# A change to a kernel

A Trainium2 kernel in raw Bass. Each change is traced through the code before it is run; then its result is given, and at the end why.

## The inputs

From the reference program:

~~~python
kernel_name = 'mk_macaron_d1_jaxref_r8_615368'
_drawn_inputs = setup_inputs
def setup_inputs(seed: int=0):
    np.random.seed(seed)
    _w = jnp.asarray
    def _L0_attn_setup():
        import jax, jax.numpy as jnp
        import numpy as np
        EPS = 1e-05
        NUM_HEADS = 16
        FEATURE_DIM = 16
        CHUNK = 64
        def _phi(x):
            f = x.shape[-1]
            return (x[..., :, None] * x[..., None, :]).reshape(*x.shape[:-1], f * f)
        key = jax.random.key(seed)
        ks = jax.random.split(key, 5)
        b, l, d = (4, 256, 128)
        h, f = (NUM_HEADS, FEATURE_DIM)
        hd = d // h
        scale = 0.02
        return {'hidden_states': jax.random.normal(ks[0], (b, l, d), jnp.float32), 'Wq': jax.random.normal(ks[1], (d, h * f), jnp.float32) * scale, 'Wk': jax.random.normal(ks[2], (d, h * f), jnp.float32) * scale, 'Wv': jax.random.normal(ks[3], (d, h * hd), jnp.float32) * scale, 'Wo': jax.random.normal(ks[4], (h * hd, d), jnp.float32) * scale}
    _L0_attn_in = _L0_attn_setup()
    def _L0_ffn_setup():
        import jax, jax.numpy as jnp
        import numpy as np
        K = 2
        CAP_FACTOR = 1.25
        key = jax.random.key(seed)
        ks = jax.random.split(key, 6)
        B, T, C, H, E = (8, 256, 128, 512, 8)
        return {'x': jax.random.normal(ks[0], (B, T, C), dtype=jnp.float32), 'Wr': jax.random.normal(ks[1], (C, E), dtype=jnp.float32) * 0.02, 'W1': jax.random.normal(ks[2], (E, C, H), dtype=jnp.float32) * 0.02, 'b1': jax.random.normal(ks[3], (E, H), dtype=jnp.float32) * 0.02, 'W2': jax.random.normal(ks[4], (E, H, C), dtype=jnp.float32) * 0.02, 'b2': jax.random.normal(ks[5], (E, C), dtype=jnp.float32) * 0.02}
    _L0_ffn_in = _L0_ffn_setup()
    _d = {'L0_attn_hidden_states': _L0_attn_in['hidden_states'], 'L0_attn_Wq': _L0_attn_in['Wq'], 'L0_attn_Wk': _L0_attn_in['Wk'], 'L0_attn_Wv': _L0_attn_in['Wv'], 'L0_attn_Wo': _L0_attn_in['Wo'], 'L0_ffn_Wr': _L0_ffn_in['Wr'], 'L0_ffn_W1': _L0_ffn_in['W1'], 'L0_ffn_b1': _L0_ffn_in['b1'], 'L0_ffn_W2': _L0_ffn_in['W2'], 'L0_ffn_b2': _L0_ffn_in['b2']}
    _x0 = _d['L0_attn_hidden_states']
    _d['L0_attn_hidden_states'] = jax.random.normal(jax.random.fold_in(jax.random.key(seed), 1), (8, 256, 128), dtype=_x0.dtype)
    del _x0
    return _d
def setup_inputs(seed=0):
    import zlib
    import numpy as np
    out = dict(_drawn_inputs(seed))
    spreads = {}
    factors = {'L0_attn_Wq': 6.404,
     'L0_attn_Wk': 6.228,
     'L0_attn_Wv': 4.762,
     'L0_attn_Wo': 4.704,
     'L0_ffn_Wr': 4.659,
     'L0_ffn_W1': 5.232,
     'L0_ffn_b1': 8.0,
     'L0_ffn_W2': 4.298,
     'L0_ffn_b2': 8.0}
    for name, (base, spread) in spreads.items():
        noise = np.random.default_rng([zlib.crc32(name.encode()), seed]).standard_normal(out[name].shape)
        drawn = base * np.exp(spread * noise) if base else spread * noise
        out[name] = jnp.asarray(drawn.astype(out[name].dtype))
    for name, factor in factors.items():
        out[name] = (out[name] * factor).astype(out[name].dtype)
    return out
~~~

## The kernel

This version passes the check below. Parts that the changes do not touch are left out, as marked.

~~~python
import concourse.bass as bass
from concourse import mybir
from contextlib import ExitStack
P = 128
B, T, C = 8, 256, 128
E, HID, K_TOP = 8, 512, 2
CAP = int(T / E * 1.25)
HEADS, F, HD = 16, 16, C // 16
TT = T // P
NT = B * TT
GB = 4
NG = B // GB
GT = GB * TT
SLOTS = E * CAP
KT = 3
SP_ = KT * P
GS = GB * CAP
HC = HID // P
NP = B // 2
PT = 2 * T
PTT = 2 * TT
LN_RING = 4
VW = 32
W1_RING = 7
WARM_UP = 64
LN_EPS = 1e-5
DEN_EPS = 1e-5
BIG = 1e30
HEAD_ORDER = [0, 2, 4, 6, 1, 3, 5, 7, 8, 10, 12, 14, 9, 11, 13, 15]
HALF = HEADS // 2
ROWS = 4 * F
LOADS = 6
A_RING = 6
ON_SCALAR = {("dph", 0, 0), ("dph", 0, 1), ("dph", 1, 0), ("dph", 1, 1), ("dpl", 0, 0), ("dpl", 1, 0),
             ("ot", 1, 0), ("v", 1), ("v", 2), ("v", 3), ("v", 6), ("v", 7),
             ("xe", 0), ("xe", 1), ("xe", 3), ("xe", 4), ("xe", 5)}
SPLIT_BEHIND = {("ln1", 0, 1): 1, ("c1", 0, 0): 2, ("ps", 0, 0): 3, ("up", 0, 0, 0): 1, ("up", 0, 0, 1): 1}
MISC = ("bt", "xt", "lg", "ps", "ot", "pw", "dph", "dpl", "yt", "cb", "qk", "v", "ox", "oT", "wo")
def weave(main, *sides):
    behind = [[] for _ in main]
    for start, every, stages in sides:
        for j, stage in enumerate(stages):
            behind[min(int(start + j * every), len(main) - 1)].append(stage)
    out = []
    for entry, extra in zip(main, behind):
        out += entry + extra
    return out
def stage_order():
    def norm(which, pair):
        return [("ln1", which, pair), ("lnx", which, pair), ("ln2", which, pair)]
    def choose(l, g):
        return [("lg", l, g, 1), ("c1", l, g), ("c2", l, g), ("ps", l, g)]
    def spread(l, g):
        return [("sm", l, g), ("pw", l, g)] + [("ot", l, g, i) for i in range(GB)]
    def dispatch(l, g):
        return [(kind, l, g, i) for i in range(GB) for kind in ("dph", "dpl")]
    def combine(l, g):
        cb = [("cb", l, g, i) for i in range(GB)]
        if (l, g) == (1, NG - 1):
            return [("yt", l, g, 1), ("yt", l, g, 2), ("yl", l, g, 1), ("yt", l, g, 3), ("ca", l, g),
                    ("yl", l, g, 2), ("yl", l, g, 3)] + cb
        return [("yt", l, g, 1), ("yt", l, g, 2), ("yl", l, g, 1), ("yl", l, g, 2)] + cb
    def weigh(l, g):
        return [("yt", l, g, 0), ("yl", l, g, 0)]
    def heads(p):
        return [("qk", p, w, c) for w in range(2) for c in range(2)]
    def experts(l, g):
        main = [[("up", l, g, 0)]]
        for e in range(E):
            if e + 1 < E:
                main.append([("up", l, g, e + 1)])
            main.append([("down", l, g, e)])
        return main
    order = [("ln1", 0, 0), ("ln1", 0, 1), ("lnx", 0, 0), ("ln2", 0, 0), ("xt", 0, 0), ("lnx", 0, 1), ("ln2", 0, 1),
        ("lg", 0, 0, 0), ("warm", 16, 0),
             ("xt", 0, 1), ("bt",)]
    c, d = choose(0, 0), dispatch(0, 0)
    order += c[:3] + [("warm", 30, 1), c[3], ("warm", 8, 2)] + weave([[x] for x in d], (4, 1, norm(0, 2)))
    order += weave(experts(0, 0), (.5, .5, norm(0, 3)), (0, 1, [("xt", 0, 2), ("lg", 0, 1, 0)]), (3.5, 1, [("xt", 0, 3)]),
                   (4.5, 1, choose(0, 1)), (4.5, 2, [("ex", 0, 0), ("ex", 0, 1), ("sq", 0)]),
                   (11, 1, spread(0, 0)[:1]), (8, 1, dispatch(0, 1)), (12, 1, spread(0, 0)[1:4]),
                   (22, 0, [("yt", 0, 0, 0), ("ot", 0, 0, 2), ("yl", 0, 0, 0), ("ot", 0, 0, 3)]))
    order += weave(experts(0, 1), (0, .5, combine(0, 0)), (2.5, 1, norm(1, 0)), (7.5, .5, [("xt", 1, 0)]), (8, .5, heads(0)),
                   (6.5, 2, spread(0, 1)[:1]), (12, 0, [("ld", 0)]), (10.5, .5, spread(0, 1)[1:]), (14, 1, weigh(0, 1)),
# ... lines 85 to 115 left out
def macaron_program(nc, x_in, wq_in, wk_in, wv_in, wo_in, wr_in, w1_in, b1_in, w2_in, b2_in, out):
    f32, f16, i32 = mybir.dt.float32, mybir.dt.float16, mybir.dt.int32
    ALU, ACT, AX = mybir.AluOpType, mybir.ActivationFunctionType, mybir.AxisListType
    ORDER = stage_order()
# ... lines 120 to 127 left out
    def before(stage, kind):
        return count_of[stage].get(kind, 0)
    ctx = ExitStack()
    with ctx:
        def sb(name, shape, dt=f32):
            return ctx.enter_context(nc.sbuf_tensor(name, shape, dt))
        def sem(name):
            return ctx.enter_context(nc.semaphore(name))
        x = sb("x", [P, NT, C])
        stats = sb("stats", [P, LN_RING, PTT, 6])
        meanvar = sb("meanvar", [P, LN_RING, PTT, 2])
        std = sb("std", [P, LN_RING, PTT])
        rstd = sb("rstd", [P, LN_RING, PTT])
        xn = sb("xn", [P, PTT, C])
        xf = sb("xf", [P, 2, 2, GT, C], f16)
        xa = sb("xa", [P, 2, 4, C], f16)
        xTf = sb("xTf", [P, 2, GT, P], f16)
        xTa = sb("xTa", [P, 2, 4, P], f16)
        lg = sb("lg", [P, GT, E])
        lmax = sb("lmax", [P, GT])
        ldiff = sb("ldiff", [P, 2, GT, E])
# ... lines 149 to 163 left out
        bias_rows = hid[0:E * HC + E, 1, 0, 0:P]
        yT = sb("yT", [P, 2, GB, SP_])
# ... lines 166 to 169 left out
        biasT = sb("biasT", [P, E * HC + E])
        wsm = sb("wsm", [P, 2, 8 + 3 * 256 - 128], f16)
        wo = sb("wo", [P, C])
# ... lines 173 to 175 left out
        wsml = amat[:, 0, :, :].rearrange("p h c -> p (h c)")[:, 0:648]
# ... lines 177 to 182 left out
        oT = sb("oT", [P, T])
        eps = sb("eps", [P, 1])
        warm = sb("warm", [P, 1])
        ident = sb("ident", [P, P])
# ... lines 187 to 193 left out
        psS = ctx.enter_context(nc.psum_tensor("psS", [P, 4, 512], f32))
        psY = ctx.enter_context(nc.psum_tensor("psY", [P, 2, 512], f32))
        psM = ctx.enter_context(nc.psum_tensor("psM", [P, 2, 512], f32))
        scr = nc.dram_tensor("qk_parts", [NP, 2, 2, 2, 2, P, T], f16, kind="Internal").ap()
        x_loaded = [sem(f"x_loaded{c}") for c in range(4)]
        wr_loaded, wqkv_loaded = sem("wr_loaded"), sem("wqkv_loaded")
        bias_loaded = sem("bias_loaded")
        w1_loaded = [sem(f"w1_loaded{c}") for c in range(E)]
        w2_loaded = [sem(f"w2_loaded{c}") for c in range(E)]
        wo_loaded = sem("wo_loaded")
        eps_made, ones_made, consts_made = sem("eps_made"), sem("ones_made"), sem("consts_made")
        zeros_made = sem("zeros_made")
        wsm_hi, wsm_split = sem("wsm_hi"), sem("wsm_split")
        w1_hi, w1_split = sem("w1_hi"), sem("w1_split")
        bank_ready = [sem(f"bank_ready{c}") for c in range(2)]
        bank_taken = [sem(f"bank_taken{c}") for c in range(2)]
        var_ready, std_ready, x_split = sem("var_ready"), sem("std_ready"), sem("x_split")
        diff_ready, exp_ready = sem("diff_ready"), sem("exp_ready")
        sel_ready, prob_split, oh_ready = sem("sel_ready"), sem("prob_split"), sem("oh_ready")
        h_ready, h_taken = sem("h_ready"), sem("h_taken")
        y_ready, y_taken = sem("y_ready"), sem("y_taken")
        yh_ready, yl_ready = sem("yh_ready"), sem("yl_ready")
        qk_hi = sem("qk_hi")
        qk_stored = [sem(f"qk_stored{c}") for c in range(4)]
        stack_loaded = [sem(f"stack_loaded{c}") for c in range(2)]
        s_ready, s_taken, a_ready = sem("s_ready"), sem("s_taken"), sem("a_ready")
        av_done, xy_taken = sem("av_done"), sem("xy_taken")
        dve_step, pool_step = sem("dve_step"), sem("pool_step")
        stored = sem("stored")
        units = [(l, g) for l in range(2) for g in range(NG)]
        def wait_ready(eng, stage):
            k = item[stage]
            eng.wait_ge(bank_ready[k % 2], k // 2 + 1)
        def wait_taken(eng, stage):
            k = item[stage]
            eng.wait_ge(bank_taken[k % 2], k // 2 + 1)
        def by_scalar(stage):
            return (stage[:2] if stage[0] in ("v", "xe") else stage[:3]) in ON_SCALAR
        def move(eng, dst, src):
            if eng is nc.scalar:
                return eng.activation(dst, src, ACT.Copy)
            return eng.tensor_copy(dst, src)
        def move_out(eng, s):
            kind, n = s[0], nth[s]
            if kind == "ot":
                _, l, g, i = s
                if l:
                    wait_ready(eng, ("cb", l - 1, g, GB - 1))
                wait_ready(eng, s)
                move(eng, ohT[:, parity(l, g), i, :, :].rearrange("p k t -> p (k t)"),
                     bank16(s)[:, 0:KT * T]).then_inc(taken(s), 1)
            elif kind in ("dph", "dpl"):
                _, l, g, i = s
                wait_ready(eng, s)
                move(eng, xe[:, parity(l, g), int(kind == "dpl"), :, i * CAP:(i + 1) * CAP],
                     bank(s)[:, 0:SLOTS].rearrange("p (e c) -> p e c", e=E)).then_inc(taken(s), 1)
            elif kind == "v":
                b = s[1]
# ... lines 252 to 267 left out
        def last_unit(stage):
            return stage[0] == "cb" and stage[1:3] == units[-1]
        def weighted(stage):
            _, l, g, k = stage
            if (l, g) == units[-1] and k >= KT - 1:
                half = k - (KT - 1)
                return KT - 1, slice(half * GB // 2, (half + 1) * GB // 2)
            return k, slice(0, GB)
        def weighted_in(stage):
            k, rows = weighted(stage)
            w = (rows.stop - rows.start) * P
            return (yp[:, nth[stage] % 2, 0:w].rearrange("p (b c) -> p b c", c=C),
                    y16[:, 0, rows, k * P:(k + 1) * P], y16[:, 1, rows, k * P:(k + 1) * P])
        def bank(stage):
            return psS[:, stage[3], :] if last_unit(stage) else psM[:, item[stage] % 2, :]
        def bank16(stage):
            return bank(stage).bitcast(f16)
        def taken(stage):
            return bank_taken[item[stage] % 2]
        def token_parts(which, p):
            if which == 1:
                return xa[:, :, :, :], xTa[:, :, :, :]
            q = slice(PTT * (p % 2), PTT * (p % 2 + 1))
            return xf[:, p // 2, :, q, :], xTf[:, :, q, :]
        def parity(l, g):
            return (l * NG + g) % 2
        WR, WQ, WV = slice(0, 8), (8, 264), 520
        def by_half(row, w, j):
            return row[:, WQ[w] + j * P:WQ[w] + (j + 1) * P].rearrange("p (f a c) -> p f a c", f=F, c=2)
        def from_heads(w, j):
            return wsml[:, WQ[w]:WQ[w] + 256].rearrange("p (a j c f) -> p j f a c", j=2, c=2, f=F)[:, j]
        def in_half(pair):
            return 4 * (pair // 4) + 2 * (pair % 2) + (pair % 4) // 2
        block = ctx.enter_context(nc.Block())
        @block.sync
        def _(sp):
            for c in range(4):
                sp.dma_start(x[:, 4 * c:4 * c + 4, :],
                             x_in[2 * c:2 * c + 2].rearrange("b (t p) c -> p (b t) c", p=P)).then_inc(x_loaded[c], 16)
                if c == 1:
                    sp.dma_start(wsml[:, WR], wr_in).then_inc(wr_loaded, 16)
                    sp.dma_start(bias_rows[0:E * HC], b1_in.rearrange("e (h c) -> (e h) c", c=P)).then_inc(bias_loaded, 16)
                    sp.dma_start(bias_rows[E * HC:], b2_in).then_inc(bias_loaded, 16)
            sp.dma_start(wsml[:, 8:264], wq_in).then_inc(wqkv_loaded, 16)
            sp.dma_start(wsml[:, 264:520], wk_in).then_inc(wqkv_loaded, 16)
            sp.dma_start(wsml[:, 520:648], wv_in).then_inc(wqkv_loaded, 16)
            sp.dma_start(wo[:, :], wo_in).then_inc(wo_loaded, 16)
            for e in range(E):
                if e >= W1_RING:
                    sp.wait_ge(w1_split, e - W1_RING + 1)
                sp.dma_start(w1s[:, e % W1_RING, :], w1_in[e]).then_inc(w1_loaded[e], 16)
                sp.dma_start(w2[:, e, :, :], w2_in[e].rearrange("(h p) c -> p h c", p=P)).then_inc(w2_loaded[e], 16)
            n_stored = 0
            for s in ORDER:
                if s[0] == "qk":
                    _, p, w, c = s
                    wait_taken(sp, s)
                    sp.dma_start(scr[p, w, c].rearrange("b a r t -> r (b a) t"),
                                 qk16[:, w, c, :, :, :]).then_inc(qk_stored[2 * w + c], 16)
                elif s[0] == "ld":
                    b = s[1]
                    p = b // 2
                    for c in range(4):
                        sp.wait_ge(qk_stored[c], 16 * (p + 1))
                    if b >= 2:
                        sp.wait_ge(s_ready, (b - 1) * HEADS // 2)
                    for j in range(2):
                        row = ROWS * j
                        q, k = scr[p, 0, j, b % 2], scr[p, 1, j, b % 2]
                        q = q.rearrange("a (f h) t -> (a f) (h t)", f=F).unsqueeze(1).broadcast_to([2 * F, 2, HALF * T])
                        k = k.rearrange("a (f h) t -> f a (h t)", f=F)
                        sp.dma_start(stack[row:row + ROWS, b % 2, 0, :, :], q).then_inc(stack_loaded[b % 2], 16)
                        for part in range(2):
                            r = row + 2 * F * part
                            sp.dma_start(stack[r:r + 2 * F, b % 2, 1, :, :], k).then_inc(stack_loaded[b % 2], 16)
                elif s[0] == "cb" and s[1] == 1:
                    _, _, g, i = s
                    wait_taken(sp, s)
                    b = g * GB + i
                    sp.dma_start(out[b].rearrange("(t p) c -> p t c", p=P),
                                 x[:, TT * b:TT * b + TT, :]).then_inc(stored, 16)
                    n_stored += 1
            sp.wait_ge(stored, 16 * n_stored)
        @block.gpsimd
        def _(pool):
            steps = [0]
            def link(ins):
                steps[0] += 1
                ins.then_inc(pool_step, 1)
                pool.wait_ge(pool_step, steps[0])
            pool.memset(eps[:, :], LN_EPS).then_inc(eps_made, 1)
            pool.memset(ident16[:, :], 0.0)
            pool.memset(ones16[:, :], 1.0).then_inc(ones_made, 1)
            pool.iota(iota_i, pattern=[[1, CAP]], base=1, channel_multiplier=0)
            pool.iota(rank_i, pattern=[[-1, E]], base=E, channel_multiplier=0)
            link(pool.memset(ident[:, :], 0.0))
            pool.affine_select(out=ident16[:, :], in_=ident16[:, :], pattern=[[-1, P]], compare_op=ALU.not_equal,
                               fill=1.0, base=0, channel_multiplier=1)
            pool.affine_select(out=ident[:, :], in_=ident[:, :], pattern=[[-1, P]], compare_op=ALU.not_equal,
                               fill=1.0, base=0, channel_multiplier=1)
            pool.affine_select(out=upper16[:, :], in_=ones16[:, :], pattern=[[1, P]], compare_op=ALU.is_gt,
                               fill=0.0, base=0, channel_multiplier=-1)
            pool.tensor_copy(iota[:, :], iota_i)
            pool.tensor_copy(rank[:, :], rank_i).then_inc(consts_made, 1)
            pool.memset(oh[:, :, :, SLOTS:], 0.0)
            pm = pmask[:, :].rearrange("p (b k a e) -> p b k a e", b=GB, k=KT, a=2)
            link(pool.memset(pmask[:, :], 1.0))
            link(pool.affine_select(out=pm, in_=pm, pattern=[[0, GB], [P, KT], [0, 2], [-CAP, E]],
                                    compare_op=ALU.is_ge, fill=0.0, base=0, channel_multiplier=1))
            last = pool.affine_select(out=pm, in_=pm, pattern=[[0, GB], [-P, KT], [0, 2], [CAP, E]],
                                      compare_op=ALU.is_gt, fill=0.0, base=CAP, channel_multiplier=-1)
            last.then_inc(consts_made, 1)
            pool.wait_ge(wsm_hi, 1)
            pool.tensor_tensor(wsm[:, 1, WR], wsml[:, WR], wsm[:, 0, WR], ALU.subtract).then_inc(wsm_split, 1)
            for e in range(E):
                pool.wait_ge(w1_hi, e + 1)
                pool.tensor_tensor(w1[:, 1, e, :], w1s[:, e % W1_RING, :], w1[:, 0, e, :], ALU.subtract).then_inc(w1_split, 1)
            pool.memset(yT[:, :, :, SLOTS:], 0.0).then_inc(zeros_made, 1)
            pool.wait_ge(wsm_hi, 2)
            for w in range(2):
                for j in range(2):
                    pool.tensor_tensor(by_half(wsm[:, 1, :], w, j), from_heads(w, j), by_half(wsm[:, 0, :], w, j), ALU.subtract)
            pool.tensor_tensor(wsm[:, 1, WV:], wsml[:, WV:], wsm[:, 0, WV:], ALU.subtract).then_inc(wsm_split, 1)
            pool.wait_ge(wsm_split, 2)
            link(pool.memset(vst[:, :, :, :, :], 0.0))
            pool.memset(vst[:, :, :, :, 2 * HD:2 * HD + 1], 1.0)
            pool.memset(vst[:, :, :, :, VW + 2 * HD + 1:VW + 2 * HD + 2], 1.0).then_inc(zeros_made, 1)
            for s in ORDER:
                if s[0] == "sc":
                    n = nth[s]
                    pool.wait_ge(s_taken, n + 1)
                    d = amat[:, n % A_RING, :, 0:2 * P].rearrange("p h (c t) -> p h c t", t=P)
                    pool.affine_select(out=d, in_=d, pattern=[[0, 2], [0, 2], [1, P]], compare_op=ALU.is_ge,
                                       fill=0.0, base=0, channel_multiplier=-1).then_inc(a_ready, 1)
        @block.scalar
        def _(act):
            act.wait_ge(eps_made, 1)
            act.activation(warm[:, :], eps[:, :], ACT.Sqrt)
            def split_w1(e):
                act.wait_ge(w1_loaded[e], 16)
                act.activation(w1[:, 0, e, :], w1s[:, e % W1_RING, :], ACT.Copy).then_inc(w1_hi, 1)
            n_w1 = 0
            for s in ORDER:
                kind = s[0]
                n = nth[s]
                if kind == "ln1":
                    act.wait_ge(var_ready, n + 1)
                    act.activation(std[:, n % LN_RING, :], meanvar[:, n % LN_RING, :, 1], ACT.Sqrt,
                                   bias=eps[:, :]).then_inc(std_ready, 1)
                elif kind == "ex":
                    act.wait_ge(sel_ready, n + 1)
                    ld = ldiff[:, parity(*s[1:])]
                    act.activation(ld, ld, ACT.Exp).then_inc(exp_ready, 1)
                elif kind == "sq":
                    act.activation(warm[:, :], eps[:, :], ACT.Sqrt)
                elif by_scalar(s):
                    move_out(act, s)
                elif kind == "up":
# ... lines 426 to 428 left out
                    if n == 0:
                        wait_taken(act, ("bt",))
                    for c in range(HC):
                        if c % 2 == 0:
                            act.wait_ge(h_ready, 2 * n + c // 2 + 1)
                        ins = act.activation(hid[:, n % 2, c, :], psS[:, 2 * (n % 2) + c // 2, (c % 2) * GS:(c % 2 + 1) * GS],
                                             ACT.Relu, bias=biasT[:, e * HC + c:e * HC + c + 1])
                    ins.then_inc(h_taken, 1)
                elif kind == "down":
                    _, l, g, e = s
                    if n == 0:
                        act.wait_ge(zeros_made, 1)
                    act.wait_ge(y_ready, n + 1)
                    act.activation(yT[:, parity(l, g), :, e * CAP:(e + 1) * CAP],
                                   psY[:, n % 2, 0:GS].rearrange("p (b c) -> p b c", b=GB), ACT.Identity,
                                   bias=biasT[:, E * HC + e:E * HC + e + 1]).then_inc(y_taken, 1)
                elif kind == "yt":
                    _, l, g, k = s
                    wait_taken(act, s)
                    if k == 0 and n:
                        wait_ready(act, ("cb",) + units[units.index((l, g)) - 1] + (GB - 1,))
                    full, hi, _ = weighted_in(s)
                    act.activation(hi, full, ACT.Copy).then_inc(yh_ready, 1)
                elif kind == "qk":
                    _, p, w, c = s
# ... lines 454 to 461 left out
                        act.wait_ge(av_done, (n - A_RING) // 2 + 1)
                    act.activation(amat[:, n % A_RING, :, :], psS[:, 2 * (n % 2):2 * (n % 2) + 2, 0:T + P], ACT.Square)\
                        .then_inc(s_taken, 1)
                elif kind == "oT":
                    wait_ready(act, s)
                    act.activation(oT[:, :], bank(s)[:, 0:T], ACT.Copy).then_inc(taken(s), 1)
                if s == ("ln1", 0, 1):
                    act.wait_ge(wr_loaded, 16)
                    act.activation(wsm[:, 0, WR], wsml[:, WR], ACT.Copy).then_inc(wsm_hi, 1)
                for _ in range(SPLIT_BEHIND.get(s, 0)):
                    split_w1(n_w1)
                    n_w1 += 1
                if s == ("up", 0, 0, 1):
                    act.wait_ge(wqkv_loaded, 48)
                    for w in range(2):
                        for j in range(2):
                            act.activation(by_half(wsm[:, 0, :], w, j), from_heads(w, j), ACT.Copy)
                    act.activation(wsm[:, 0, WV:], wsml[:, WV:], ACT.Copy).then_inc(wsm_hi, 1)
            assert n_w1 == E
        @block.vector
        def _(dve):
            steps = [0]
            def link(ins):
                steps[0] += 1
                ins.then_inc(dve_step, 1)
                dve.wait_ge(dve_step, steps[0])
            def over_experts(t):
                return t[:, :].unsqueeze(2).broadcast_to([P, GT, E])
            ranks = rank[:, :].unsqueeze(1).broadcast_to([P, GT, E])
            dve.wait_ge(consts_made, 1)
            for s in ORDER:
                kind = s[0]
                n = nth[s]
                if kind == "bt":
                    wait_ready(dve, s)
                    dve.tensor_copy(biasT[:, :], bank(s)[:, 0:E * HC + E]).then_inc(taken(s), 1)
                elif kind == "ln1":
                    _, which, p = s
                    if which == 0:
                        dve.wait_ge(x_loaded[p], 16)
                    else:
                        for b in (2 * p, 2 * p + 1):
                            wait_taken(dve, ("cb", 0, b // GB, b % GB) if which == 1 else ("wo", b))
                    for i in range(PTT):
                        ins = dve.bn_stats(stats[:, n % LN_RING, i, :], x[:, PTT * p + i, :])
                    link(ins)
                    for i in range(PTT):
                        ins = dve.bn_aggr(meanvar[:, n % LN_RING, i, :], stats[:, n % LN_RING, i, :])
                    ins.then_inc(var_ready, 1)
                elif kind == "lnx":
                    _, which, p = s
                    r = nth[("ln1",) + s[1:]] % LN_RING
                    dve.wait_ge(std_ready, nth[("ln1",) + s[1:]] + 1)
                    link(dve.reciprocal(rstd[:, r, :], std[:, r, :]))
                    for i in range(PTT):
                        ins = dve.tensor_scalar(xn[:, i, :], x[:, PTT * p + i, :], meanvar[:, r, i, 0:1],
                                                rstd[:, r, i:i + 1], ALU.subtract, ALU.mult)
                    link(ins)
                elif kind == "ln2":
                    _, which, p = s
                    parts = token_parts(which, p)[0]
                    if which == 1 and p:
                        wait_ready(dve, ("xt", 1, p - 1))
                    elif which == 2:
                        wait_ready(dve, ("dpl", 0, p // 2, GB - 1))
                    link(dve.tensor_copy(parts[:, 0], xn[:, :, :]))
                    dve.tensor_tensor(parts[:, 1], xn[:, :, :], parts[:, 0], ALU.subtract).then_inc(x_split, 1)
                elif kind == "xt":
                    dst = token_parts(*s[1:])[1]
                    wait_ready(dve, s)
                    dve.tensor_copy(dst.rearrange("p a t c -> p a (t c)"),
                                    bank16(s).rearrange("p (a n) -> p a n", a=2)).then_inc(taken(s), 1)
                elif kind == "lg":
                    _, l, g, half = s
                    wait_ready(dve, s)
                    dve.tensor_reduce(lg[:, PTT * half:PTT * (half + 1), :],
                                      bank(s)[:, 0:PTT * 2 * E].rearrange("p (t a e) -> p t e a", t=PTT, a=2),
                                      AX.X, ALU.add).then_inc(taken(s), 1)
                    if half:
                        wait_taken(dve, s)
                        link(dve.tensor_reduce(lmax[:, :], lg[:, :, :], AX.X, ALU.max))
                        dve.tensor_tensor(ldiff[:, parity(l, g)], lg[:, :, :], over_experts(lmax), ALU.subtract).then_inc(diff_ready, 1)
                elif kind == "c1":
                    ld = ldiff[:, parity(*s[1:])]
                    dve.wait_ge(diff_ready, n + 1)
                    link(dve.scalar_tensor_tensor(out=cand[:, :, :], in0=ld, scalar=0.0, in1=ranks,
                                                  op0=ALU.is_ge, op1=ALU.mult))
# ... lines 549 to 555 left out
                    link(dve.tensor_tensor(cand[:, :, :], cand[:, :, :], ranks, ALU.mult))
                    link(dve.tensor_reduce(cmax[:, :], cand[:, :, :], AX.X, ALU.max))
                    link(dve.tensor_tensor(rest[:, :, :], cand[:, :, :], over_experts(cmax), ALU.is_equal))
                    dve.tensor_tensor(sel[:, :, :, :].rearrange("p a b e -> p b a e"),
                                      sel1[:, :, :].rearrange("p (b a) e -> p b a e", a=TT),
                                      rest[:, :, :].rearrange("p (b a) e -> p b a e", a=TT), ALU.add).then_inc(sel_ready, 1)
                elif kind == "sm":
                    dve.wait_ge(exp_ready, n + 1)
                    lexp = ldiff[:, parity(*s[1:])]
                    link(dve.tensor_reduce(esum[:, :], lexp, AX.X, ALU.add))
                    link(dve.reciprocal(cmax[:, :], esum[:, :]))
                    link(dve.scalar_tensor_tensor(out=prob[:, :, :], in0=lexp, scalar=0.5,
                                                  in1=over_experts(cmax), op0=ALU.mult, op1=ALU.mult))
                    link(dve.tensor_copy(p16[:, :, 0, :], prob[:, :, :]))
                    dve.tensor_tensor(p16[:, :, 1, :], prob[:, :, :], p16[:, :, 0, :], ALU.subtract).then_inc(prob_split, 1)
                elif kind == "ps":
                    wait_ready(dve, s)
                    dve.scalar_tensor_tensor(out=key[:, :, :, :].rearrange("p a b e -> p (a b e)"),
                                             in0=bank(s)[:, 0:GT * E], scalar=1.0,
                                             in1=sel[:, :, :, :].rearrange("p a b e -> p (a b e)"),
                                             op0=ALU.add, op1=ALU.mult).then_inc(taken(s), 1)
                    wait_taken(dve, s)
                    if s[1]:
                        wait_ready(dve, ("ot", s[1] - 1, s[2], GB - 1))
                    for i in range(GB):
                        dve.tensor_tensor(
# ... lines 582 to 585 left out
                elif kind == "pw":
# ... lines 587 to 591 left out
                    if before(s, "yt"):
                        dve.wait_ge(yl_ready, before(s, "yt"))
                    dve.tensor_tensor(pm, bank(s)[:, 0:GB * KT * 2 * E], pmask[:, :], ALU.mult).then_inc(taken(s), 1)
                    wait_taken(dve, s)
# ... lines 596 to 638 left out
        def _(pe):
            mm = pe.matmul
            def take_bank(stage):
                k = item[stage]
                if k >= 2:
                    pe.wait_ge(bank_taken[k % 2], k // 2)
            def three(dst, lhs, rhs):
                mm(dst, lhs(0), rhs(0), start=True, stop=False)
                mm(dst, lhs(0), rhs(1), start=False, stop=False)
                return mm(dst, lhs(1), rhs(0), start=False, stop=True)
            def combine_tiles(dst, l, g, i, tiles, opened=False):
                for t in range(TT):
                    for k in tiles:
                        for a in range(2):
                            ins = mm(dst[:, t * P:(t + 1) * P], ohT[:, parity(l, g), i, k, t * P:(t + 1) * P],
                                     y16[:, a, i, k * P:(k + 1) * P], start=(not opened and k + a == 0),
                                     stop=(k == KT - 1 and a == 1 and (t == TT - 1 or not opened)))
                return ins
            pe.wait_ge(ones_made, 1)
            def keep_warm(count):
                for _ in range(count):
                    mm(psS[:, 0, 0:P], ones16[:, :], ones16[:, :], start=True, stop=True)
            keep_warm(WARM_UP)
            pe.wait_ge(consts_made, 1)
            for s in ORDER:
# ... lines 664 to 666 left out
                    if not last_unit(s):
                        take_bank(s)
                    m = bank(s)
                last = None
                if kind == "warm":
                    keep_warm(s[1])
                elif kind == "bt":
                    pe.wait_ge(bias_loaded, 32)
                    nb = E * HC + E
                    last = pe.transpose(m[:, 0:nb], bias_rows, ident[0:nb, 0:nb])
                elif kind == "xt":
                    pe.wait_ge(x_split, nth[("ln2",) + s[1:]] + 1)
                    src = token_parts(*s[1:])[0]
                    m16 = bank16(s)
# ... lines 681 to 684 left out
                elif kind == "lg":
                    _, l, g, half = s
                    wait_taken(pe, ("xt", 2 * l, 2 * g + half))
                    if n == 0:
                        pe.wait_ge(wsm_split, 1)
# ... lines 690 to 712 left out
                            o = (i * KT + k) * 2 * E
                            for t in range(TT):
                                last = mm(m[:, o:o + 2 * E], oh[:, parity(*s[1:]), TT * i + t, k * P:(k + 1) * P],
                                          p16[:, TT * i + t, :, :], start=(t == 0), stop=(t == TT - 1))
                elif kind in ("dph", "dpl"):
                    i = s[3]
                    if kind == "dph":
                        pe.wait_ge(oh_ready, nth[("ps",) + s[1:3]] * GB + i + 1)
                    for t in range(TT):
                        last = mm(m[:, 0:SLOTS], xf[:, parity(*s[1:3]), int(kind == "dpl"), TT * i + t, :],
                                  oh[:, parity(*s[1:3]), TT * i + t, 0:SLOTS],
                                  start=(t == 0), stop=(t == TT - 1))
                elif kind == "up":
                    _, l, g, e = s
                    u = parity(l, g)
                    if e == 0:
                        for i in range(GB):
                            wait_taken(pe, ("dph", l, g, i))
                            wait_taken(pe, ("dpl", l, g, i))
                    if n < E:
                        pe.wait_ge(w1_split, e + 1)
# ... lines 734 to 737 left out
                    for c in range(HC):
                        dst = psS[:, 2 * (n % 2) + c // 2, (c % 2) * GS:(c % 2 + 1) * GS]
                        ins = three(dst, lambda a: w1[:, a, e, c * P:(c + 1) * P], lambda a: xe[:, u, a, e, :])
                        if c % 2:
                            ins.then_inc(h_ready, 1)
                elif kind == "down":
                    _, l, g, e = s
# ... lines 745 to 851 left out
INPUTS = ["L0_attn_hidden_states", "L0_attn_Wq", "L0_attn_Wk", "L0_attn_Wv", "L0_attn_Wo",
          "L0_ffn_Wr", "L0_ffn_W1", "L0_ffn_b1", "L0_ffn_W2", "L0_ffn_b2"]
def kernel(**inputs):
# ... lines 855 to 859 left out
    for name in INPUTS:
        a = np.ascontiguousarray(inputs[name])
        arrays[f"in_{name}"] = a
        args.append(nc.dram_tensor(f"in_{name}", a.shape, mybir.dt.from_np(a.dtype), kind="ExternalInput").ap())
    args.append(nc.dram_tensor("out", (B, T, C), mybir.dt.float32, kind="ExternalOutput").ap())
# ... lines 865 to 867 left out
~~~

## The check

Each version is built for the chip and then run in the instruction-level simulator with its race detector on. The run must end, and the outputs must be finite and agree with the reference within bounds. A version can fail by a data race, a semaphore race, a deadlock, NaN or inf, wrong values, a read of memory that it has not written, or a refusal by the build. The simulator fills memory that was never written with NaN and refuses most reads of bytes that still belong to an earlier tile. The race detector takes semaphore waits and drains, with what follows from them, as order. Queue order serves between TensorE's matmuls and transposes, except in the row-tile case below; on another engine it does not order a compute instruction's write after an earlier compute instruction's read, whatever the distance. It also counts as data races, when nothing orders them, two engines on one PSUM bank and 32-partition quadrant, reads included; two matmuls from different row tiles of one tiling mode into one bank and quadrant; and two Pool instructions in which different Q7 cores both read or both write the same 16 partitions, the cores being counted from each operand's start partition. A wait on an engine's compute instruction covers its earlier compute instructions. Most reads of SBUF or PSUM bytes last written under another tensor's name are refused, padding included.

## Change 1, to the kernel above

~~~diff
--- before.py
+++ after.py
@@ -34,8 +34,9 @@
 ON_SCALAR = {("dph", 0, 0), ("dph", 0, 1), ("dph", 1, 0), ("dph", 1, 1), ("dpl", 0, 0), ("dpl", 1, 0),
              ("ot", 1, 0), ("v", 1), ("v", 2), ("v", 3), ("v", 6), ("v", 7),
              ("xe", 0), ("xe", 1), ("xe", 3), ("xe", 4), ("xe", 5)}
-SPLIT_BEHIND = {("ln1", 0, 1): 1, ("c1", 0, 0): 2, ("ps", 0, 0): 3, ("up", 0, 0, 0): 1, ("up", 0, 0, 1): 1}
-MISC = ("bt", "xt", "lg", "ps", "ot", "pw", "dph", "dpl", "yt", "cb", "qk", "v", "ox", "oT", "wo")
+SPLIT_BEHIND = {("nm", 0, 1): 1, ("c2", 0, 0): 2, ("ps", 0, 0): 1, ("up", 0, 0, 0): 1, ("up", 0, 0, 1): 1,
+                ("up", 0, 0, 2): 1, ("up", 0, 0, 3): 1}
+MISC = ("wc", "rx", "rl", "bt", "xt", "lg", "ps", "ot", "pw", "dph", "dpl", "yt", "cb", "qk", "v", "ox", "oT", "wo")
 def weave(main, *sides):
     behind = [[] for _ in main]
     for start, every, stages in sides:
@@ -71,11 +72,10 @@
                 main.append([("up", l, g, e + 1)])
             main.append([("down", l, g, e)])
         return main
-    order = [("ln1", 0, 0), ("ln1", 0, 1), ("lnx", 0, 0), ("ln2", 0, 0), ("xt", 0, 0), ("lnx", 0, 1), ("ln2", 0, 1),
-        ("lg", 0, 0, 0), ("warm", 16, 0),
-             ("xt", 0, 1), ("bt",)]
+    order = [("wc",), ("rx", 0), ("ln1", 0, 0), ("rx", 1), ("ln1", 0, 1), ("warm", 6, 0), ("rl", 0), ("nm", 0, 0),
+             ("rl", 1), ("nm", 0, 1), ("warm", 30, 1), ("bt",)]
     c, d = choose(0, 0), dispatch(0, 0)
-    order += c[:3] + [("warm", 30, 1), c[3], ("warm", 8, 2)] + weave([[x] for x in d], (4, 1, norm(0, 2)))
+    order += c[1:3] + [("warm", 10, 2), c[3], ("warm", 8, 3)] + weave([[x] for x in d], (4, 1, norm(0, 2)))
     order += weave(experts(0, 0), (.5, .5, norm(0, 3)), (0, 1, [("xt", 0, 2), ("lg", 0, 1, 0)]), (3.5, 1, [("xt", 0, 3)]),
                    (4.5, 1, choose(0, 1)), (4.5, 2, [("ex", 0, 0), ("ex", 0, 1), ("sq", 0)]),
                    (11, 1, spread(0, 0)[:1]), (8, 1, dispatch(0, 1)), (12, 1, spread(0, 0)[1:4]),
@@ -138,7 +138,11 @@
         meanvar = sb("meanvar", [P, LN_RING, PTT, 2])
         std = sb("std", [P, LN_RING, PTT])
         rstd = sb("rstd", [P, LN_RING, PTT])
-        xn = sb("xn", [P, PTT, C])
+        xn = sb("xn", [P, 2, PTT, C])
+        nmr = sb("nmr", [P, 2, PTT])
+        xr = sb("xr", [P, 2, PTT * P])
+        wrc = sb("wrc", [P, E])
+        mean = sb("mean", [P, P])
         xf = sb("xf", [P, 2, 2, GT, C], f16)
         xa = sb("xa", [P, 2, 4, C], f16)
         xTf = sb("xTf", [P, 2, GT, P], f16)
@@ -208,6 +212,9 @@
         bank_ready = [sem(f"bank_ready{c}") for c in range(2)]
         bank_taken = [sem(f"bank_taken{c}") for c in range(2)]
         var_ready, std_ready, x_split = sem("var_ready"), sem("std_ready"), sem("x_split")
+        mean_made = sem("mean_made")
+        nm_ready, first_hi, first_split = sem("nm_ready"), sem("first_hi"), sem("first_split")
+        diff_scaled = sem("diff_scaled")
         diff_ready, exp_ready = sem("diff_ready"), sem("exp_ready")
         sel_ready, prob_split, oh_ready = sem("sel_ready"), sem("prob_split"), sem("oh_ready")
         h_ready, h_taken = sem("h_ready"), sem("h_taken")
@@ -218,7 +225,7 @@
         stack_loaded = [sem(f"stack_loaded{c}") for c in range(2)]
         s_ready, s_taken, a_ready = sem("s_ready"), sem("s_taken"), sem("a_ready")
         av_done, xy_taken = sem("av_done"), sem("xy_taken")
-        dve_step, pool_step = sem("dve_step"), sem("pool_step")
+        dve_step, pool_step, act_step = sem("dve_step"), sem("pool_step"), sem("act_step")
         stored = sem("stored")
         units = [(l, g) for l in range(2) for g in range(NG)]
         def wait_ready(eng, stage):
@@ -301,22 +308,25 @@
         block = ctx.enter_context(nc.Block())
         @block.sync
         def _(sp):
-            for c in range(4):
+            def load_x(c):
                 sp.dma_start(x[:, 4 * c:4 * c + 4, :],
                              x_in[2 * c:2 * c + 2].rearrange("b (t p) c -> p (b t) c", p=P)).then_inc(x_loaded[c], 16)
-                if c == 1:
-                    sp.dma_start(wsml[:, WR], wr_in).then_inc(wr_loaded, 16)
-                    sp.dma_start(bias_rows[0:E * HC], b1_in.rearrange("e (h c) -> (e h) c", c=P)).then_inc(bias_loaded, 16)
-                    sp.dma_start(bias_rows[E * HC:], b2_in).then_inc(bias_loaded, 16)
-            sp.dma_start(wsml[:, 8:264], wq_in).then_inc(wqkv_loaded, 16)
-            sp.dma_start(wsml[:, 264:520], wk_in).then_inc(wqkv_loaded, 16)
-            sp.dma_start(wsml[:, 520:648], wv_in).then_inc(wqkv_loaded, 16)
-            sp.dma_start(wo[:, :], wo_in).then_inc(wo_loaded, 16)
+            load_x(0)
+            load_x(1)
+            sp.dma_start(bias_rows[0:E * HC], b1_in.rearrange("e (h c) -> (e h) c", c=P)).then_inc(bias_loaded, 16)
+            sp.dma_start(bias_rows[E * HC:], b2_in).then_inc(bias_loaded, 16)
             for e in range(E):
                 if e >= W1_RING:
                     sp.wait_ge(w1_split, e - W1_RING + 1)
                 sp.dma_start(w1s[:, e % W1_RING, :], w1_in[e]).then_inc(w1_loaded[e], 16)
                 sp.dma_start(w2[:, e, :, :], w2_in[e].rearrange("(h p) c -> p h c", p=P)).then_inc(w2_loaded[e], 16)
+                if e in (1, 2):
+                    load_x(e + 1)
+                elif e == 4:
+                    sp.dma_start(wsml[:, 8:264], wq_in).then_inc(wqkv_loaded, 16)
+                    sp.dma_start(wsml[:, 264:520], wk_in).then_inc(wqkv_loaded, 16)
+                    sp.dma_start(wsml[:, 520:648], wv_in).then_inc(wqkv_loaded, 16)
+                    sp.dma_start(wo[:, :], wo_in).then_inc(wo_loaded, 16)
             n_stored = 0
             for s in ORDER:
                 if s[0] == "qk":
@@ -361,6 +371,7 @@
             pool.iota(iota_i, pattern=[[1, CAP]], base=1, channel_multiplier=0)
             pool.iota(rank_i, pattern=[[-1, E]], base=E, channel_multiplier=0)
             link(pool.memset(ident[:, :], 0.0))
+            pool.memset(mean[:, :], 1.0 / P).then_inc(mean_made, 1)
             pool.affine_select(out=ident16[:, :], in_=ident16[:, :], pattern=[[-1, P]], compare_op=ALU.not_equal,
                                fill=1.0, base=0, channel_multiplier=1)
             pool.affine_select(out=ident[:, :], in_=ident[:, :], pattern=[[-1, P]], compare_op=ALU.not_equal,
@@ -377,6 +388,10 @@
             last = pool.affine_select(out=pm, in_=pm, pattern=[[0, GB], [-P, KT], [0, 2], [CAP, E]],
                                       compare_op=ALU.is_gt, fill=0.0, base=CAP, channel_multiplier=-1)
             last.then_inc(consts_made, 1)
+            for p in range(2):
+                pool.wait_ge(first_hi, p + 1)
+                parts = token_parts(0, p)[0]
+                pool.tensor_tensor(parts[:, 1], xn[:, p], parts[:, 0], ALU.subtract).then_inc(first_split, 1)
             pool.wait_ge(wsm_hi, 1)
             pool.tensor_tensor(wsm[:, 1, WR], wsml[:, WR], wsm[:, 0, WR], ALU.subtract).then_inc(wsm_split, 1)
             for e in range(E):
@@ -401,6 +416,7 @@
                                        fill=0.0, base=0, channel_multiplier=-1).then_inc(a_ready, 1)
         @block.scalar
         def _(act):
+            act.dma_start(wsml[:, WR], wr_in).then_inc(wr_loaded, 16)
             act.wait_ge(eps_made, 1)
             act.activation(warm[:, :], eps[:, :], ACT.Sqrt)
             def split_w1(e):
@@ -414,8 +430,26 @@
                     act.wait_ge(var_ready, n + 1)
                     act.activation(std[:, n % LN_RING, :], meanvar[:, n % LN_RING, :, 1], ACT.Sqrt,
                                    bias=eps[:, :]).then_inc(std_ready, 1)
+                elif kind == "rx":
+                    p = s[1]
+                    wait_ready(act, s)
+                    act.activation(xr[:, p, :], bank(s), ACT.Copy).then_inc(taken(s), 1)
+                elif kind == "nm":
+                    p = s[2]
+                    act.wait_ge(nm_ready, p + 1)
+                    for i in range(PTT):
+                        ins = act.activation(xn[:, p, i, :], x[:, PTT * p + i, :], ACT.Identity,
+                                             bias=nmr[:, p, i:i + 1], scale=rstd[:, p, i:i + 1])
+                    ins.then_inc(act_step, 1)
+                    act.wait_ge(act_step, p + 1)
+                    act.activation(token_parts(0, p)[0][:, 0], xn[:, p], ACT.Copy).then_inc(first_hi, 1)
+                elif kind == "bt":
+                    wait_ready(act, s)
+                    act.activation(biasT[:, :], bank(s)[:, 0:E * HC + E], ACT.Copy).then_inc(taken(s), 1)
                 elif kind == "ex":
                     act.wait_ge(sel_ready, n + 1)
+                    if n == 0:
+                        act.wait_ge(diff_scaled, 1)
                     ld = ldiff[:, parity(*s[1:])]
                     act.activation(ld, ld, ACT.Exp).then_inc(exp_ready, 1)
                 elif kind == "sq":
@@ -465,7 +499,7 @@
                 elif kind == "oT":
                     wait_ready(act, s)
                     act.activation(oT[:, :], bank(s)[:, 0:T], ACT.Copy).then_inc(taken(s), 1)
-                if s == ("ln1", 0, 1):
+                if s == ("bt",):
                     act.wait_ge(wr_loaded, 16)
                     act.activation(wsm[:, 0, WR], wsml[:, WR], ACT.Copy).then_inc(wsm_hi, 1)
                 for _ in range(SPLIT_BEHIND.get(s, 0)):
@@ -492,9 +526,26 @@
             for s in ORDER:
                 kind = s[0]
                 n = nth[s]
-                if kind == "bt":
+                if kind == "wc":
+                    dve.wait_ge(wr_loaded, 16)
                     wait_ready(dve, s)
-                    dve.tensor_copy(biasT[:, :], bank(s)[:, 0:E * HC + E]).then_inc(taken(s), 1)
+                    dve.tensor_tensor(wrc[:, :], wsml[:, WR], bank(s)[:, 0:E], ALU.subtract).then_inc(taken(s), 1)
+                elif kind == "rl":
+                    p = s[1]
+                    wait_ready(dve, s)
+                    ins = dve.tensor_copy(lg[:, PTT * p:PTT * (p + 1), :],
+                                          bank(s)[:, 0:PTT * E].rearrange("p (t e) -> p t e", e=E))
+                    ins.then_inc(taken(s), 1)
+                    if p:
+                        wait_taken(dve, s)
+                        link(dve.tensor_reduce(lmax[:, :], lg[:, :, :], AX.X, ALU.max))
+                        dve.tensor_tensor(ldiff[:, 0], lg[:, :, :], over_experts(lmax), ALU.subtract).then_inc(diff_ready, 1)
+                elif kind == "nm":
+                    p = s[2]
+                    dve.wait_ge(std_ready, p + 1)
+                    link(dve.reciprocal(rstd[:, p, :], std[:, p, :]))
+                    dve.scalar_tensor_tensor(out=nmr[:, p, :], in0=meanvar[:, p, :, 0], scalar=-1.0, in1=rstd[:, p, :],
+                                             op0=ALU.mult, op1=ALU.mult).then_inc(nm_ready, 1)
                 elif kind == "ln1":
                     _, which, p = s
                     if which == 0:
@@ -513,8 +564,10 @@
                     r = nth[("ln1",) + s[1:]] % LN_RING
                     dve.wait_ge(std_ready, nth[("ln1",) + s[1:]] + 1)
                     link(dve.reciprocal(rstd[:, r, :], std[:, r, :]))
+                    if n < 2:
+                        dve.wait_ge(first_split, n + 1)
                     for i in range(PTT):
-                        ins = dve.tensor_scalar(xn[:, i, :], x[:, PTT * p + i, :], meanvar[:, r, i, 0:1],
+                        ins = dve.tensor_scalar(xn[:, n % 2, i, :], x[:, PTT * p + i, :], meanvar[:, r, i, 0:1],
                                                 rstd[:, r, i:i + 1], ALU.subtract, ALU.mult)
                     link(ins)
                 elif kind == "ln2":
@@ -524,8 +577,8 @@
                         wait_ready(dve, ("xt", 1, p - 1))
                     elif which == 2:
                         wait_ready(dve, ("dpl", 0, p // 2, GB - 1))
-                    link(dve.tensor_copy(parts[:, 0], xn[:, :, :]))
-                    dve.tensor_tensor(parts[:, 1], xn[:, :, :], parts[:, 0], ALU.subtract).then_inc(x_split, 1)
+                    link(dve.tensor_copy(parts[:, 0], xn[:, n % 2]))
+                    dve.tensor_tensor(parts[:, 1], xn[:, n % 2], parts[:, 0], ALU.subtract).then_inc(x_split, 1)
                 elif kind == "xt":
                     dst = token_parts(*s[1:])[1]
                     wait_ready(dve, s)
@@ -559,6 +612,10 @@
                     dve.tensor_tensor(sel[:, :, :, :].rearrange("p a b e -> p b a e"),
                                       sel1[:, :, :].rearrange("p (b a) e -> p b a e", a=TT),
                                       rest[:, :, :].rearrange("p (b a) e -> p b a e", a=TT), ALU.add).then_inc(sel_ready, 1)
+                    if n == 0:
+                        dve.tensor_tensor(ldiff[:, 0], ldiff[:, 0],
+                                          rstd[:, 0:2, :].rearrange("p r t -> p (r t)").unsqueeze(2).broadcast_to([P, GT, E]),
+                                          ALU.mult).then_inc(diff_scaled, 1)
                 elif kind == "sm":
                     dve.wait_ge(exp_ready, n + 1)
                     lexp = ldiff[:, parity(*s[1:])]
@@ -670,6 +727,21 @@
                 last = None
                 if kind == "warm":
                     keep_warm(s[1])
+                elif kind == "wc":
+                    pe.wait_ge(mean_made, 1)
+                    pe.wait_ge(wr_loaded, 16)
+                    last = mm(m[:, 0:E], mean[:, :], wsml[:, WR], start=True, stop=True)
+                elif kind == "rx":
+                    p = s[1]
+                    pe.wait_ge(x_loaded[p], 16)
+                    for t in range(PTT):
+                        last = pe.transpose(m[:, t * P:(t + 1) * P], x[:, PTT * p + t, :], ident[:, :])
+                elif kind == "rl":
+                    p = s[1]
+                    wait_taken(pe, ("wc",))
+                    wait_taken(pe, ("rx", p))
+                    for t in range(PTT):
+                        last = mm(m[:, t * E:(t + 1) * E], xr[:, p, t * P:(t + 1) * P], wrc[:, :], start=True, stop=True)
                 elif kind == "bt":
                     pe.wait_ge(bias_loaded, 32)
                     nb = E * HC + E
@@ -716,6 +788,8 @@
                                           p16[:, TT * i + t, :, :], start=(t == 0), stop=(t == TT - 1))
                 elif kind in ("dph", "dpl"):
                     i = s[3]
+                    if kind == "dph" and s[1:3] == (0, 0):
+                        pe.wait_ge(first_split, i // 2 + 1)
                     if kind == "dph":
                         pe.wait_ge(oh_ready, nth[("ps",) + s[1:3]] * GB + i + 1)
                     for t in range(TT):
~~~

### Trace

1. Hunks in order:
- `SPLIT_BEHIND`: the eight `split_w1` calls move. `MISC` gains `wc`, `rx`, `rl`.
- `stage_order`: a new prologue. Norm, transpose and logits stages of pairs 0 and 1 are gone, and `c[0]` is dropped.
- Buffers: `xn` is doubled; `nmr`, `xr`, `wrc`, `mean` are new.
- Semaphores: `mean_made`, `nm_ready`, `first_hi`, `first_split`, `diff_scaled`, `act_step`.
- SP: loads reordered. ACT issues the `wr_in` load.
- Pool: `mean` memset, then low-half subtracts into `xf` before the `wsm`/`w1` splits.
- ACT: `rx`, `nm`, `bt`, an extra wait in `ex`, and the `wsm` copy moved behind `bt`.
- DVE: `wc`, `rl`, `nm`, `xn` indexed by `n % 2`, and scaling after `c2`.
- PE: `wc`, `rx`, `rl`, and a `first_split` wait in `dph`.

2. Bank counts. Items: wc 0, rx0 1, rx1 2, rl0 3, rl1 4, bt 5, ps 6. Is any bank taken before it is read out? rx1 waits `bank_taken[0]`>=1 (wc, DVE). rl0 waits `bank_taken[1]`>=1 (rx0, ACT). rl1 waits `bank_taken[0]`>=2 (rx1). bt waits `bank_taken[1]`>=2 (rl0). Each increment is gated by the PE fill before it, so the changing reader engines do not mix counts.

3. Operands. `wc` multiplies `mean` (128x128 of 1/128) by `wsml[:, WR]`, giving column means on all partitions. `mean_made` and `wr_loaded` cover both. The DVE subtract has one PSUM input, which is legal. `rx` makes four fp32 transposes of 128 columns, exactly 512 words and one bank. `rl` takes `lhsT` as channels by tokens and `wrc` as channels by 8, giving tokens by 8 in columns t*8. Each is a single `start=True` matmul, so the bank-wide bit clearing the Trainium skill's PSUM page describes costs no data.

4. Are the values right? x·(W − mean W) is the centred dot product, lacking only `rstd`. The maximum per token is unchanged by a positive scale. After `c2`, `ldiff[:, 0]` is multiplied by `rstd[:, 0:2, :]`, eight tile values in the order of `GT`. `ex` waits `diff_scaled` for n=0. Part of `c2` is left out; its printed steps are linked.

5. Is `rl` ordered inside DVE? rl1 executes `wait_taken(dve, s)`, then links the maximum reduce, then writes `ldiff` with `diff_ready` reaching 1. c1(0,0) waits 1. That wait covers the rl0 copy too.

6. Normalisation. DVE `nm` waits `std_ready` p+1, links `rstd`, writes `nmr`, and increments `nm_ready`. ACT reads them after `nm_ready`, writes `xn[:, p]`, waits `act_step` p+1, and copies to `xf` high. Pool waits `first_hi` p+1, subtracts, and increments `first_split`. PE dph i waits i//2+1: 1, 1, 2, 2, matching tiles 0-3 and 4-7. Could lnx(0,2) overwrite `xn[:, 0]` too early? `if n < 2: dve.wait_ge(first_split, n + 1)` closes that, transitively for the ACT read. Trip n=2 follows the linked reciprocal of n=1, which covers ln2's reads of slot 0.

7. `bt` on ACT: PE waits `bias_loaded` 32, both bias loads being issued before the `w1` loop. `up` n=0 waits for `bt` taken before reading `biasT`, and `hid[:, 1]` is written only at n=1, after the transpose.

8. SP ring. At e=7 SP waits `w1_split` >= 1. Slot 0 is split by ACT behind nm(0,1) and then by Pool after `wsm_hi` 1, which ACT gives at `bt`. The wqkv loads are issued at e=4, ahead of that wait. No cycle here.

9. Split counts on ACT. Total is 1+2+1+1+1+1+1 = 8, so `assert n_w1 == E` holds. By stage: nm(0,1) gives w1_hi 1; c2 gives 3; ps gives 4; up0 gives 5; up1 gives 6; up2 gives 7; up3 gives 8. PE at up e waits `w1_split` e+1. up0 needs 1, up1 needs 2, and both are met.

10. Who else depends on the split loop being finished? Pool runs `for e in range(E): pool.wait_ge(w1_hi, e + 1)`, and only after that loop `pool.memset(yT[:, :, :, SLOTS:], 0.0).then_inc(zeros_made, 1)`. ACT at `down` n=0 runs `act.wait_ge(zeros_made, 1)`. `experts` appends up0, up1, down0, up2, down1, up3, and `weave` keeps that main order while only adding side stages behind entries.

11. Running ACT by hand: after up(0,0,1), `n_w1` is 6 and `w1_hi` reaches 6. ACT also issues the wqkv copies there, `wsm_hi` 2. It then reaches down(0,0,0) and waits `zeros_made` >= 1. Pool has finished e=5 and at e=6 waits `w1_hi` >= 7. That seventh increment is ACT's `split_w1(6)`, behind up(0,0,2), later in ACT's own stream than the blocked wait. ACT waits for Pool and Pool waits for ACT.

12. Can something else raise `zeros_made`? The other printed increment, on the second `vst` column memset, stands later in the Pool program still. No hunk moves the `yT` memset. In the old table, 1+2+3+1+1 = 8 splits were complete by up(0,0,1), just before down(0,0,0), so the former wait was satisfiable. The new `up` entries 2 and 3 cross that point.

13. Remaining: `xn`, `xr`, `mean` and the small tiles add about 6.6 KiB per partition; the full SBUF total cannot be formed from the printed lines. Stage `warm` uses only PE on `psS` bank 0 before experts fill it. DMA from the ACT queue into `wsml` is legal.

14. Forecast: the ACT/Pool cycle at `zeros_made` against `w1_hi` 7 does not depend on timing, and every access checked ahead of it is ordered. The run should stall at the first `down` of the first unit, with PE and DVE starved behind it. That is a deadlock.

Verdict before the run: it deadlocks (chance of passing: 3 in 100).

### Result

The version deadlocked.

~~~text
DeadlockException: Deadlock detected!
simulate(): machine quiescent with 29 timeline(s) still parked — deadlock:
  core 0 I-1301: parked on SemWait { wait: SyncWait { sync_type: semaphore, id: 133, ant_name: Some("bank_ready1"), wait_mode: sem_ge_imm, wait_value: Some(10), wait_reg: None }, receive_overhead_ns: 7 }
  core 0 I-2214: parked on SemWait { wait: SyncWait { sync_type: semaphore, id: 150, ant_name: Some("h_taken"), wait_mode: sem_ge_imm, wait_value: Some(3), wait_reg: None }, receive_overhead_ns: 12 }
  core 0 I-258: parked on SemWait { wait: SyncWait { sync_type: semaphore, id: 130, ant_name: Some("w1_hi"), wait_mode: sem_ge_imm, wait_value: Some(7), wait_reg: None }, receive_overhead_ns: 35 }
[cut]
~~~

## Trying a fix

Steps 10 and 11 already found this fault. The parked wait on `w1_hi` for 7 is Pool's at e=6, ahead of the `yT` memset. PE's parked wait on `h_taken` for 3 fits ACT having read out only `up` 0 and 1 before `down`. The memset must not follow the split loop.

~~~diff
--- before.py
+++ after.py
@@ -389,4 +389,5 @@
                                       compare_op=ALU.is_gt, fill=0.0, base=CAP, channel_multiplier=-1)
             last.then_inc(consts_made, 1)
+            pool.memset(yT[:, :, :, SLOTS:], 0.0).then_inc(zeros_made, 1)
             for p in range(2):
                 pool.wait_ge(first_hi, p + 1)
@@ -398,5 +399,4 @@
                 pool.wait_ge(w1_hi, e + 1)
                 pool.tensor_tensor(w1[:, 1, e, :], w1s[:, e % W1_RING, :], w1[:, 0, e, :], ALU.subtract).then_inc(w1_split, 1)
-            pool.memset(yT[:, :, :, SLOTS:], 0.0).then_inc(zeros_made, 1)
             pool.wait_ge(wsm_hi, 2)
             for w in range(2):
~~~

The first `zeros_made` increment then needs nothing from ACT, so `down` passes and ACT reaches splits 7 and 8, which PE needs only at `up` 6 and 7. The second increment still follows the `wsm_split` wait, so the count stays two. The memset writes only padding columns of `yT`. The risks are a left-out view sharing those bytes or using the old position as a guard, and a fault in the new prologue that the deadlock hid. Chance of passing: 83 in 100.

The patched version passed the check.

The run confirms that `down` no longer waits on the split loop and that no left-out view objects to the earlier memset; the patched version was not run on a chip. The patch cures the fault and keeps the whole change. "The memset must not follow the split loop" is too strong: `("up", 0, 0, 1): 3` in `SPLIT_BEHIND` is another place, untried. That PE waits on `h_taken` rests on left-out lines.

## Why change 1 failed

The rule comes from the code: each engine's stream meets its waits in order, so a wait must not stand ahead of work on which its own increment depends. The old table put all 1 + 2 + 3 + 1 + 1 = 8 splits before the first `down`, which protected the same Pool and ACT lines. A chip would hang too (not run), since the Trainium skill's hang page names unsatisfiable semaphore waits as a cause.

The trace in hindsight. The forecast was right. Step 1 is wrong in two details that do not touch the verdict. The `ln1` stages of pairs 0 and 1 stay in the order, and only their `lnx`, `ln2`, `xt` and `lg` stages go. Of the eight splits, the fourth stays behind `("ps", 0, 0)`. Step 4 is too broad where it calls the printed steps of `c2` linked: the add into `sel` only increments `sel_ready`. Steps 9 to 11 decided it, and step 12 rightly found no other printed increment that comes sooner. Recounted and holding: items 0 to 6 and their bank waits, 8 splits in both tables, and the growth of 2048 + 4096 + 512 + 32 + 32 = 6720 bytes. Step 4 rested partly on the left-out part of `c2`, and step 13 did not form the full space total. The patched version settles those doubts for the simulator, since it keeps every other line of the change. The run showed no second fault.

To carry over. When per-item work on one engine is moved later in its stream, list what the partner engine issues after its loop over those items, and check that the first engine waits for none of it before its last item.
